# A change to a kernel

A Trainium2 kernel in Tile for eight cores. Each change is traced through the code before it is run; then its result is given, and at the end why.

## The inputs

From the reference program:

~~~python
kernel_name = 'mk_adaln_d1_jaxref_r4_d3448b'
~~~

The reference program's inputs, by name, type and shape, before any split over the cores:

~~~text
L0_attn_x: bfloat16 [2, 4096, 256]
L0_attn_f_in_proj: bfloat16 [1024, 256]
L0_attn_f_conv_w: bfloat16 [512, 1, 4]
L0_attn_f_conv_b: bfloat16 [512]
L0_attn_f_x_proj: bfloat16 [96, 512]
L0_attn_f_dt_w: bfloat16 [512, 64]
L0_attn_f_dt_b: bfloat16 [512]
L0_attn_f_A_log: bfloat16 [512, 16]
L0_attn_f_D: bfloat16 [512]
L0_attn_f_out_proj: bfloat16 [256, 512]
L0_attn_b_in_proj: bfloat16 [1024, 256]
L0_attn_b_conv_w: bfloat16 [512, 1, 4]
L0_attn_b_conv_b: bfloat16 [512]
L0_attn_b_x_proj: bfloat16 [96, 512]
L0_attn_b_dt_w: bfloat16 [512, 64]
L0_attn_b_dt_b: bfloat16 [512]
L0_attn_b_A_log: bfloat16 [512, 16]
L0_attn_b_D: bfloat16 [512]
L0_attn_b_out_proj: bfloat16 [256, 512]
L0_attn_ln_g: bfloat16 [256]
L0_attn_ln_b: bfloat16 [256]
L0_ffn_w1_w: bfloat16 [1024, 256]
L0_ffn_w1_s: bfloat16 [1024]
L0_ffn_w2_w: bfloat16 [1024, 256]
L0_ffn_w2_s: bfloat16 [1024]
L0_ffn_h1_w: bfloat16 [1024, 1024]
L0_ffn_h1_s: bfloat16 [1024]
L0_ffn_h2_w: bfloat16 [1024, 1024]
L0_ffn_h2_s: bfloat16 [1024]
L0_ffn_w3_w: bfloat16 [256, 1024]
L0_ffn_w3_s: bfloat16 [256]
L0_c: bfloat16 [2, 256]
L0_wmod: bfloat16 [256, 1536]
~~~

## The kernel

This version passes the check below.

~~~python
from concourse import mybir
import concourse.bass as bass
from concourse.kernels.custom_comms.mesh import tile_mesh_allgather_device, tile_mesh_alltoall_device
F = mybir.dt.float32
BF = mybir.dt.bfloat16
ACT = mybir.ActivationFunctionType
ALU = mybir.AluOpType
ALLC = ("core_a", "core_b", "hbm")
GROUPS = [list(range(8))]
EPS = 1e-5
NCH = 8
T = 512
def input_shard_spec():
    s = {
        "L0_attn_x": ("core_a", None, None),
        "L0_c": ("core_a", None),
        "L0_ffn_w3_w": (None, ALLC),
    }
    for n in ("w1", "w2", "h1", "h2"):
        s[f"L0_ffn_{n}_w"] = (ALLC, None)
        s[f"L0_ffn_{n}_s"] = (ALLC,)
    return s
def kernel(tc, ins, outs):
    nc = tc.nc
    V, S, G, PE, SP = nc.vector, nc.scalar, nc.gpsimd, nc.tensor, nc.sync
    ins = {k: v[(slice(None),) * len(v.shape)] for k, v in ins.items()}
    out = outs[0]
    x_in = ins["L0_attn_x"][0].rearrange("(n p) m -> n p m", p=128)
    pid_sp = SP.partition_id()
    dir_sp = (pid_sp // 2) % 2
    half_sp = pid_sp % 2
    k_sp = pid_sp % 4
    pid_v = V.partition_id()
    dir_v = (pid_v // 2) % 2
    pid_a = S.partition_id()
    dir_a = (pid_a // 2) % 2
    base_a = (pid_a // 4) * 4
    from contextlib import ExitStack
    es = ExitStack()
    with es:
        pool = lambda name, bufs, **k: es.enter_context(tc.tile_pool(name=name, bufs=bufs, **k))
        cst = pool("cst", 1)
        dram = pool("dram", 1, space=bass.MemoryType.DRAM)
        dramr = pool("dramr", 2, space=bass.MemoryType.DRAM)
        w1 = pool("w1", 1)
        w2 = pool("w2", 2)
        w3 = pool("w3", 3)
        w4 = pool("w4", 4)
        wa = pool("wa", 4)
        psd = pool("psd", 2, space=bass.MemoryType.PSUM)
        psy = pool("psy", 1, space=bass.MemoryType.PSUM)
        psg = pool("psg", 3, space=bass.MemoryType.PSUM)
        def gbank(name="pg"):
            return psg.tile([128, 512], F, name=name, tag="pg")
        xin = {}
        def load_x(c):
            xt = w2.tile([128, 4, 256], BF, name="xt")
            for k in range(4):
                ti = 4 * c + k
                SP.dma_start(out=xt[:, k, :], in_=x_in[bass.ds(dir_sp * (31 - 2 * ti) + ti, 1)].rearrange("n p m -> (n p) m"))
            xin[c] = xt
        load_x(0)
        def staged(name, shape):
            d = dram.tile([2] + shape, BF, name=f"st_{name}")
            for i, p in enumerate(("f", "b")):
                (SP if i == 0 else S).dma_start(out=d[i], in_=ins[f"L0_attn_{p}_{name}"])
            return d
        st_ip = staged("in_proj", [1024, 256])
        st_cw = staged("conv_w", [512, 1, 4])
        st_cb = staged("conv_b", [512])
        st_xp = staged("x_proj", [96, 512])
        st_dw = staged("dt_w", [512, 64])
        st_db = staged("dt_b", [512])
        st_al = staged("A_log", [512, 16])
        st_D = staged("D", [512])
        st_op = staged("out_proj", [256, 512])
        cT = cst.tile([128, 2], BF, name="cT")
        SP.dma_start(out=cT[:], in_=ins["L0_c"].rearrange("o (b p) -> p (o b)", p=128))
        wmod = cst.tile([128, 2, 1536], BF, name="wmod")
        S.dma_start(out=wmod[:], in_=ins["L0_wmod"].rearrange("(b p) e -> p b e", p=128))
        I = cst.tile([128, 128], BF, name="I")
        IJ = cst.tile([128, 2, 128], BF, name="IJ")
        P = cst.tile([128, 128], BF, name="P")
        mask = cst.tile([128, 32], BF, name="mask")
        G.memset(IJ[:], 1.0)
        G.affine_select(out=IJ[:, 0, :], in_=IJ[:, 0, :], compare_op=ALU.is_equal, fill=0.0, base=0, pattern=[[-1, 128]], channel_multiplier=1)
        G.affine_select(out=IJ[:, 1, :], in_=IJ[:, 1, :], compare_op=ALU.is_equal, fill=0.0, base=-127, pattern=[[1, 128]], channel_multiplier=1)
        V.tensor_copy(I[:], IJ[:, 0, :])
        V.tensor_copy(P[:], IJ[:, bass.ds(dir_v, 1), :].rearrange("p a b -> p (a b)"))
        J = IJ[:, 1, :]
        V.tensor_reduce(out=mask[:], in_=IJ[:, 0, :].rearrange("p (q j) -> p j q", q=4), op=ALU.max, axis=mybir.AxisListType.X)
        ipx = w3.tile([128, 4, 256], BF, name="ipx", tag="h")
        ipz = w3.tile([128, 2, 256], BF, name="ipz", tag="hc")
        ipd = st_ip[bass.ds(dir_sp, 1)].rearrange("a (h p) m -> (a p) h m", p=128)
        own = half_sp * 2
        oth = 2 - half_sp * 2
        SP.dma_start(out=ipx[:, 0:2, :], in_=ipd[:, bass.ds(own, 2), :])
        SP.dma_start(out=ipx[:, 2:4, :], in_=ipd[:, bass.ds(oth, 2), :])
        SP.dma_start(out=ipz[:], in_=ipd[:, bass.ds(own + 4, 2), :])
        cw = cst.tile([128, 4, 4], BF, name="cw")
        cwd = st_cw[bass.ds(dir_sp, 1)].rearrange("a (h p) o k -> (a p) h (o k)", p=128)
        SP.dma_start(out=cw[:, 0:2, :], in_=cwd[:, bass.ds(own, 2), :])
        SP.dma_start(out=cw[:, 2:4, :], in_=cwd[:, bass.ds(oth, 2), :])
        cb = cst.tile([128, 4, 1], BF, name="cb")
        cbd = st_cb[bass.ds(dir_sp, 1)].rearrange("a (h p o) -> (a p) h o", p=128, o=1)
        SP.dma_start(out=cb[:, 0:2, :], in_=cbd[:, bass.ds(own, 2), :])
        SP.dma_start(out=cb[:, 2:4, :], in_=cbd[:, bass.ds(oth, 2), :])
        xp = w3.tile([96, 4, 128], BF, name="xp", tag="hc")
        xpd = st_xp[bass.ds(dir_sp, 1)].rearrange("a r (h c) -> (a r) h c", c=128)
        SP.dma_start(out=xp[:, 0:2, :], in_=xpd[:, bass.ds(own, 2), :])
        SP.dma_start(out=xp[:, 2:4, :], in_=xpd[:, bass.ds(oth, 2), :])
        dw = cst.tile([128, 2, 64], BF, name="dw")
        SP.dma_start(out=dw[:], in_=st_dw[bass.ds(dir_sp, 1)].rearrange("a (h p) r -> (a p) h r", p=128)[:, bass.ds(own, 2), :])
        al = cst.tile([128, 2, 16], BF, name="al")
        SP.dma_start(out=al[:], in_=st_al[bass.ds(dir_sp, 1)].rearrange("a (h p) r -> (a p) h r", p=128)[:, bass.ds(own, 2), :])
        dbD = cst.tile([128, 2, 2, 1], BF, name="dbD")
        for i, d in enumerate((st_db, st_D)):
            SP.dma_start(out=dbD[:, i], in_=d[bass.ds(dir_sp, 1)].rearrange("a (h p o) -> (a p) h o", p=128, o=1)[:, bass.ds(own, 2), :])
        opw = w3.tile([128, 2, 256], BF, name="opw", tag="hc")
        opd = st_op[bass.ds(dir_sp, 1)].rearrange("a (b p) (h c) -> (a p) b h c", p=128, c=256)
        SP.dma_start(out=opw[:].rearrange("p b (o c) -> p b o c", o=1), in_=opd[:, :, bass.ds(half_sp, 1), :])
        csf = cst.tile([128, 2], F, name="csf")
        S.activation(csf[:], cT[:], ACT.Silu)
        csp = cst.tile([128, 3, 2], BF, name="csp")
        r1 = cst.tile([128, 2], F, name="r1")
        r2 = cst.tile([128, 2], F, name="r2")
        V.tensor_copy(csp[:, 0], csf[:])
        V.tensor_sub(r1[:], csf[:], csp[:, 0])
        V.tensor_copy(csp[:, 1], r1[:])
        V.tensor_sub(r2[:], r1[:], csp[:, 1])
        V.tensor_copy(csp[:, 2], r2[:])
        pm = gbank()
        for i, v in enumerate((1, 0, 4, 3)):
            for mb in range(2):
                n = 0
                for part in range(3):
                    for kb in range(2):
                        PE.matmul(pm[:, i * 2 + mb:i * 2 + mb + 1], wmod[:, kb, v * 256 + mb * 128:v * 256 + mb * 128 + 128], csp[:, part, kb:kb + 1], start=(n == 0), stop=(n == 5))
                        n += 1
        modp = cst.tile([128, 4, 2], F, name="modp")
        V.tensor_copy(modp[:].rearrange("p a b -> p (a b)"), pm[:, 0:8])
        V.tensor_scalar_add(modp[:, 0:3:2, :], modp[:, 0:3:2, :], 1.0)
        CA, SA, CB, SB = (lambda mb, i=i: modp[:, i, mb:mb + 1] for i in range(4))
        cwf = cst.tile([128, 16], F, name="cwf")
        V.tensor_copy(cwf[:], cw[:].rearrange("p a b -> p (a b)"))
        cbf = cst.tile([128, 4], F, name="cbf")
        V.tensor_copy(cbf[:], cb[:].rearrange("p a b -> p (a b)"))
        dbDf = cst.tile([128, 2, 2], F, name="dbDf")
        V.tensor_copy(dbDf[:], dbD[:].rearrange("p a b o -> p a (b o)"))
        dg = wa.tile([128, 16, 128], BF, name="dg", tag="a")
        for i in range(16):
            (V if i % 2 == 0 else V).tensor_scalar_mul(dg[:, i, :], I[:], cwf[:, i:i + 1])
        Wt = cst.tile([128, 4, 2, 512], BF, name="Wt")
        for tap in range(4):
            for mb in range(2):
                pw = gbank()
                for g in range(4):
                    PE.matmul(pw[:, g * 128:(g + 1) * 128], ipx[:, g, mb * 128:(mb + 1) * 128], dg[:, g * 4 + tap, :], start=True, stop=True)
                if mb == 0:
                    V.tensor_copy(Wt[:, tap, mb, :], pw[:])
                else:
                    S.copy(Wt[:, tap, mb, :], pw[:])
        Wz = cst.tile([128, 2, 256], BF, name="Wz")
        pw = gbank()
        for mb in range(2):
            for g in range(2):
                PE.matmul(pw[:, mb * 256 + g * 128:mb * 256 + (g + 1) * 128], ipz[:, g, mb * 128:(mb + 1) * 128], I[:], start=True, stop=True)
        V.tensor_copy(Wz[:].rearrange("p a b -> p (a b)"), pw[:])
        xpA = cst.tile([128, 4, 80], BF, name="xpA")
        xpB = cst.tile([128, 4, 16], BF, name="xpB")
        pw = gbank()
        pw4 = pw[:, 0:384].rearrange("p (g c) -> p g c", g=4)
        for g in range(4):
            PE.matmul(pw4[:, g, :], xp[:, g, :], I[0:96, 0:96], start=True, stop=True)
        V.tensor_copy(xpA[:, :, 0:64], pw4[:, :, 0:64])
        V.tensor_copy(xpA[:, :, 64:80], pw4[:, :, 80:96])
        V.tensor_copy(xpB[:], pw4[:, :, 64:80])
        dwT = cst.tile([64, 2, 128], BF, name="dwT")
        pw = gbank()
        for g in range(2):
            PE.matmul(pw[0:64, g * 128:(g + 1) * 128], dw[:, g, :], I[:], start=True, stop=True)
        V.tensor_copy(dwT[:].rearrange("p a b -> p (a b)"), pw[0:64, 0:256])
        opT = cst.tile([128, 2, 256], BF, name="opT")
        pw = gbank()
        for g in range(2):
            for mb in range(2):
                PE.matmul(pw[:, g * 256 + mb * 128:g * 256 + (mb + 1) * 128], opw[:, mb, g * 128:(g + 1) * 128], I[:], start=True, stop=True)
        V.tensor_copy(opT[:].rearrange("p a b -> p (a b)"), pw[:])
        Aneg = cst.tile([128, 32], F, name="Aneg")
        S.activation(Aneg[:], al[:].rearrange("p a b -> p (a b)"), ACT.Exp)
        V.tensor_scalar_mul(Aneg[:], Aneg[:], -1.0)
        dD = cst.tile([128, 2, 128], BF, name="dD")
        for g in range(2):
            V.tensor_scalar_mul(dD[:, g, :], I[:], dbDf[:, 1, g:g + 1])
        nh = cst.tile([128, 4], F, name="nh")
        G.memset(nh[:], -0.5)
        halo = cst.tile([128, 2, 3], BF, name="halo")
        G.memset(halo[:], 0.0)
        hl = cst.tile([128, 2, 16], F, name="hl")
        V.memset(hl[:], 0.0)
        send = cst.tile([128, 8, 256], BF, name="send")
        G.memset(send[:], 0.0)
        wown = cst.tile([128, 22 * 128], BF, name="wown", tag="ev")
        wall = cst.tile([128, 8, 22 * 128], BF, name="wall")
        modb = cst.tile([128, 4, 256], F, name="modb")
        def prep_ffn():
            wn = {}
            for n, cols in (("w1", 256), ("w2", 256), ("h1", 1024), ("h2", 1024)):
                t = (w2 if cols == 1024 else w1).tile([128, cols], BF, name=f"nat_{n}", tag={"w1": "xn2_0", "w2": "xn2_1"}.get(n, "hA"))
                SP.dma_start(out=t[:], in_=ins[f"L0_ffn_{n}_w"])
                s1 = cst.tile([128, 1], BF, name=f"s_{n}")
                SP.dma_start(out=s1[:], in_=ins[f"L0_ffn_{n}_s"].rearrange("(p o) -> p o", o=1))
                s1f = cst.tile([128, 1], F, name=f"sf_{n}")
                V.tensor_copy(s1f[:], s1[:])
                d = cst.tile([128, 128], BF, name=f"d_{n}")
                V.tensor_scalar_mul(d[:], I[:], s1f[:])
                wn[n] = (t, d)
            t3 = cst.tile([128, 2, 128], BF, name="nat_w3")
            SP.dma_start(out=t3[:], in_=ins["L0_ffn_w3_w"].rearrange("(b p) k -> p b k", p=128))
            s3 = cst.tile([128, 2], BF, name="s_w3")
            SP.dma_start(out=s3[:], in_=ins["L0_ffn_w3_s"].rearrange("(b p) -> p b", p=128))
            s3f = cst.tile([128, 2], F, name="sf_w3")
            V.tensor_copy(s3f[:], s3[:])
            d3 = cst.tile([128, 2, 128], BF, name="d_w3")
            for b in range(2):
                V.tensor_scalar_mul(d3[:, b, :], I[:], s3f[:, b:b + 1])
            blocks = []
            for n, nb in (("w1", 2), ("w2", 2), ("h1", 8), ("h2", 8)):
                t, d = wn[n]
                blocks += [(t[:, k * 128:(k + 1) * 128], d[:]) for k in range(nb)]
            blocks += [(t3[:, b, :], d3[:, b, :]) for b in range(2)]
            yield
            for i0 in range(0, 22, 4):
                bl = blocks[i0:i0 + 4]
                pw = gbank()
                for i, (l, r) in enumerate(bl):
                    PE.matmul(pw[:, i * 128:(i + 1) * 128], l, r, start=True, stop=True)
                yield
                S.copy(wown[:, i0 * 128:(i0 + len(bl)) * 128], pw[:, 0:len(bl) * 128])
            tile_mesh_allgather_device(tc, wall[:], wown[:], "R P F -> S P R F", replica_groups=GROUPS)
            yield
            csb = cst.tile([128, 3, 2, 128], BF, name="csb", tag="recv4")
            V.tensor_copy(csb[:], csp[:].unsqueeze(3).broadcast_to([128, 3, 2, 128]))
            lnt = w2.tile([128, 2, 256], BF, name="lnt", tag="th")
            for i, n in enumerate(("ln_g", "ln_b")):
                SP.dma_start(out=lnt[:, i, :], in_=ins[f"L0_attn_{n}"].rearrange("(o m) -> o m", o=1).broadcast_to([128, 256]))
            def bc(v):
                pw = gbank()
                n = 0
                for part in range(3):
                    for kb in range(2):
                        PE.matmul(pw[:, 0:256], csb[:, part, kb, :], wmod[:, kb, v * 256:(v + 1) * 256], start=(n == 0), stop=(n == 5))
                        n += 1
                return pw
            def gate(pw, dst):
                sg = w1.tile([128, 256], F, name="sg", tag="t2")
                ab = w2.tile([128, 256], F, name="ab", tag="x1_0")
                V.tensor_scalar(sg[:], pw[:, 0:256], 0.0, 2.0, ALU.is_ge, ALU.mult)
                V.tensor_scalar_add(sg[:], sg[:], -1.0)
                V.tensor_mul(ab[:], sg[:], pw[:, 0:256])
                V.scalar_tensor_tensor(dst, ab[:], 0.25, sg[:], ALU.max, ALU.mult)
            ga = w1.tile([128, 256], F, name="ga", tag="d2")
            pw = bc(2)
            yield
            gate(pw, ga[:])
            pw = bc(5)
            yield
            gate(pw, modb[:, 3, :])
            yield
            V.tensor_mul(modb[:, 0, :], ga[:], lnt[:, 0, :])
            pw = bc(1)
            yield
            V.scalar_tensor_tensor(modb[:, 1, :], pw[:, 0:256], 1.0, ga[:], ALU.add, ALU.mult)
            pw = bc(0)
            yield
            V.tensor_add(modb[:, 2, :], pw[:, 0:256], lnt[:, 1, :])
            V.tensor_mul(modb[:, 2, :], modb[:, 2, :], ga[:])
            yield
            for r in range(8):
                G.tensor_mul(wall[:, r, 20 * 128:22 * 128], wall[:, r, 20 * 128:22 * 128], modb[:, 3, :])
                yield
        ch = {}
        def rstd(var_ap, n, eps, name):
            ve = w2.tile([128, 4], F, name="ve_" + name)
            V.tensor_scalar_add(ve[:, 0:n], var_ap, eps)
            rs = w2.tile([128, 4], F, name="rs_" + name)
            G.tensor_tensor(rs[:, 0:n], ve[:, 0:n], nh[:, 0:n], ALU.pow)
            return rs
        def norm(c):
            xt = xin.pop(c)
            st = w2.tile([128, 4, 6], F, name="st")
            mv = w2.tile([128, 4, 2], F, name="mv")
            for k in range(4):
                V.bn_stats(st[:, k, :], xt[:, k, :])
                if k == 1:
                    yield
            for k in range(4):
                V.bn_aggr(mv[:, k, :], st[:, k, :])
            rs = rstd(mv[:, :, 1], 4, EPS, "p")
            yield
            xn = xns[c] = w1.tile([128, 4, 256], BF, name="xn")
            for k in range(4):
                V.tensor_scalar(xn[:, k, :], xt[:, k, :], mv[:, k, 0:1], rs[:, k:k + 1], ALU.subtract, ALU.mult)
            if c + 2 < NCH:
                load_x(c + 2)
            yield
        xns = {}
        def prologue(c):
            d = ch[c] = {}
            xn = xns.pop(c)
            hT = w1.tile([128, 2, 3 + T], BF, name="hT")
            G.tensor_copy(hT[:, :, 0:3], halo[:])
            pts = []
            for mb in range(2):
                pt = gbank()
                pts.append(pt)
                for k in range(4):
                    PE.matmul(pt[:, k * 128:(k + 1) * 128], xn[:, k, mb * 128:(mb + 1) * 128], P[:], start=True, stop=True)
            yield
            for mb in range(2):
                S.activation(hT[:, mb, 3:], pts[mb][:], ACT.Identity, bias=SA(mb), scale=CA(mb))
            xz = w2.tile([128, 6, T], BF, name="xz")
            xi, zs = d["xi"], d["zs"] = xz[:, 0:4, :], xz[:, 4:6, :]
            for g in range(4):
                pt = gbank()
                for tap in range(4):
                    for mb in range(2):
                        PE.matmul(pt[:], Wt[:, tap, mb, g * 128:(g + 1) * 128], hT[:, mb, tap:tap + T], start=(tap == 0 and mb == 0), stop=(tap == 3 and mb == 1), skip_group_check=True)
                    if tap == 1:
                        yield
                if g == 0:
                    G.tensor_copy(halo[:], hT[:, :, T:T + 3])
                yield
                S.activation(xz[:, g, :], pt[:], ACT.Identity, bias=cbf[:, g:g + 1])
            pts = []
            for g in range(2):
                pt = gbank()
                pts.append(pt)
                for mb in range(2):
                    PE.matmul(pt[:], Wz[:, mb, g * 128:(g + 1) * 128], hT[:, mb, 3:3 + T], start=(mb == 0), stop=(mb == 1))
            yield
            for g in range(2):
                S.copy(xz[:, 4 + g, :], pts[g][:])
            xzf = xz[:].rearrange("p a b -> p (a b)")
            S.activation(xzf, xzf, ACT.Silu)
            yield
            pt = gbank()
            for g in range(4):
                PE.matmul(pt[0:80, :], xpA[:, g, :], xi[:, g, :], start=(g == 0), stop=(g == 3))
            pt2 = gbank()
            pb = pt2[:, 0:128].rearrange("p (b s) -> p b s", s=16)
            for b in range(8):
                for par in range(2):
                    for g in range(4):
                        PE.matmul(pb[64 * par:64 * par + 64, b, :], xi[:, g, b::8], xpB[:, g, :], start=(g == 0), stop=(g == 3))
            yield
            dcs = w1.tile([80, T], BF, name="dcs")
            S.copy(dcs[:], pt[0:80, :])
            dc = d["dc"] = dramr.tile([16, T], BF, name="dcd")
            SP.dma_start(out=dc[:], in_=dcs[64:80, :])
            BT = w2.tile([128, 8, 8], BF, name="BT")
            pv = pt2[:, 0:128].rearrange("p (b pp r s) -> p b pp r s", b=8, pp=4, r=2)
            for par in range(2):
                V.tensor_copy(BT[64 * par:64 * par + 64].rearrange("p b (pp s) -> p b pp s", pp=4), pv[64 * par:64 * par + 64, :, :, par, :])
            dgB = d["dgB"] = w2.tile([128, 8, 32, 8], BF, name="dgB")
            half_dgB = lambda b0: G.tensor_mul(dgB[:, b0:b0 + 4], mask[:].unsqueeze(1).unsqueeze(3).broadcast_to([128, 4, 32, 8]), BT[:, b0:b0 + 4].unsqueeze(2).broadcast_to([128, 4, 32, 8]))
            half_dgB(0)
            pts = []
            for g in range(2):
                pt = gbank()
                pts.append(pt)
                PE.matmul(pt[:], dwT[:, g, :], dcs[0:64, :], start=True, stop=True)
            yield
            dt = d["dt"] = w2.tile([128, 2, T], BF, name="dt")
            for g in range(2):
                S.activation(dt[:, g, :], pts[g][:], ACT.Softplus, bias=dbDf[:, 0, g:g + 1])
            half_dgB(4)
            u = w1.tile([128, 2, T], BF, name="u")
            for g in range(2):
                V.tensor_mul(u[:, g, :], dt[:, g, :], xi[:, g, :])
            yield
            uT = d["uT"] = w2.tile([128, 2, 8, 128], BF, name="uT")
            for g in range(2):
                pts = []
                for b0 in range(0, 8, 4):
                    pt = gbank()
                    pts.append(pt)
                    for b in range(4):
                        for par in range(2):
                            PE.matmul(pt[64 * par:64 * par + 64, b * 128:(b + 1) * 128], u[:, g, b0 + b::8], I[:], start=True, stop=True)
                yield
                for i, b0 in enumerate((0, 4)):
                    S.copy(uT[:, g, b0:b0 + 4, :].rearrange("p a b -> p (a b)"), pts[i][:])
            yield
        recv = {}
        NP = 16 * NCH
        A_, PD_, H_, HC_, CQ_, YAC_ = {}, {}, {}, {}, {}, {}
        def idx(n):
            return n // 16, n % 8, (n // 8) % 2
        def e_cq(n):
            c, p, g = idx(n)
            t = CQ_[n] = w4.tile([128, 2, T], BF, name="Cq")
            SP.dma_start(out=t[:], in_=ch[c]["dc"][2 * p:2 * p + 2, :].unsqueeze(0).broadcast_to([128, 2, T]))
        def e_exp(n):
            c, p, g = idx(n)
            a = A_[n] = wa.tile([128, 2, T], F, name="a")
            for s in range(2):
                i = g * 16 + 2 * p + s
                S.activation(a[:, s, :], ch[c]["dt"][:, g, :], ACT.Exp, scale=Aneg[:, i:i + 1])
        def e_pd(n):
            c, p, g = idx(n)
            par, pp = p % 2, p // 2
            uT, dgB = ch[c]["uT"], ch[c]["dgB"]
            pd = PD_[n] = psd.tile([128, T, 2], F, name="pd")
            for b in range(8):
                for q in range(2):
                    r = 64 * par + 32 * q
                    PE.matmul(pd[:, q * 256 + b:(q + 1) * 256:8, :], uT[r:r + 32, g, b, :], dgB[r:r + 32, b, :, 2 * pp:2 * pp + 2], start=True, stop=True, skip_group_check=True)
        def e_scan(n):
            c, p, g = idx(n)
            h = H_[n] = w3.tile([128, 2, T], BF, name="h")
            a, pd = A_.pop(n), PD_.pop(n)
            for s in range(2):
                V.tensor_tensor_scan(h[:, s, :], a[:, s, :], pd[:, :, s], hl[:, g, 2 * p + s:2 * p + s + 1], ALU.mult, ALU.add)
        def e_hc(n):
            c, p, g = idx(n)
            h = H_.pop(n)
            hc = HC_[n] = w3.tile([128, 2, T], BF, name="hc")
            G.tensor_mul(hc[:], h[:], CQ_.pop(n)[:])
            if c + 1 < NCH:
                G.tensor_copy(hl[:, g, 2 * p:2 * p + 2], h[:, :, T - 1])
        def e_yac(n):
            c, p, g = idx(n)
            if p == 0:
                YAC_[c, g] = psy.tile([128, T], F, name="yac")
                PE.matmul(YAC_[c, g][:], dD[:, g, :], ch[c]["xi"][:, g, :], start=True, stop=False, skip_group_check=True)
            hc = HC_.pop(n)
            for s in range(2):
                PE.matmul(YAC_[c, g][:], I[:], hc[:, s, :], start=False, stop=(p == 7 and s == 1), skip_group_check=True)
        def post(c):
            zs = ch[c]["zs"]
            yg = w1.tile([128, 2, T], BF, name="yg")
            for g in range(2):
                V.tensor_mul(yg[:, g, :], YAC_[c, g][:], zs[:, g, :])
                yield
            snd = send
            for k in range(0, 4, 2):
                po = gbank()
                for kk in range(2):
                    for g in range(2):
                        PE.matmul(po[:, kk * 256:(kk + 1) * 256], yg[:, g, (k + kk) * 128:(k + kk + 1) * 128], opT[:, g, :], start=(g == 0), stop=(g == 1))
                yield
                for kk in range(2):
                    slot = base_a + (k + kk) + dir_a * (3 - 2 * (k + kk))
                    S.copy(snd[:, bass.ds(slot, 1), :].rearrange("p a b -> p (a b)"), po[:, kk * 256:(kk + 1) * 256])
            rv = recv[c] = cst.tile([128, 8, 256], BF, name=f"recv{c}", tag=f"recv{c if c < 5 else 8 - c}")
            tile_mesh_alltoall_device(tc, rv[:], snd[:], replica_groups=GROUPS)
            yield
        def ffn(c):
            js = (c, NCH - 1 - c)
            last = c == NCH - 1
            x1s, xn2s, pfs, xos, ths = [], [], [], [], []
            for ji, j in enumerate(js):
                xo = w2.tile([128, 256], BF, name="xo")
                xos.append(xo)
                SP.dma_start(out=xo[:], in_=x_in[bass.ds(k_sp + 4 * j, 1)].rearrange("n p m -> (n p) m"))
            yield
            for ji, j in enumerate(js):
                pf = gbank()
                rf, rb = recv[j], recv[NCH - 1 - j]
                for hh, (r_, M, sl) in enumerate(((rf, I[:], (0, 1, 4, 5)), (rb, J, (2, 3, 6, 7)))):
                    for n, s_ in enumerate(sl):
                        PE.matmul(pf[:, hh * 256:(hh + 1) * 256], M, r_[:, s_, :], start=(n == 0), stop=(n == 3))
                yield
                th = w2.tile([128, 512], BF, name="th")
                ths.append(th)
                S.activation(th[:], pf[:], ACT.Tanh, scale=0.5)
            def mixA(ji):
                xo, th = xos[ji], ths[ji]
                st = w2.tile([128, 2, 6], F, name="st2")
                mv = w2.tile([128, 2, 2], F, name="mv2")
                dd = w2.tile([128, 256], BF, name="dd")
                V.tensor_add(dd[:], th[:, 0:256], th[:, 256:512])
                V.bn_stats(st[:, 0, :], xo[:])
                V.bn_stats(st[:, 1, :], dd[:])
                for i in range(2):
                    V.bn_aggr(mv[:, i, :], st[:, i, :])
                ve = w2.tile([128, 2], F, name="ve2")
                V.tensor_scalar_add(ve[:, 0:1], mv[:, 0, 1:2], EPS)
                V.tensor_scalar_add(ve[:, 1:2], mv[:, 1, 1:2], 16 * EPS)
                rs = w2.tile([128, 2], F, name="rs2")
                G.tensor_tensor(rs[:], ve[:], nh[:, 0:2], ALU.pow)
                t3 = w2.tile([128, 256], BF, name="t3")
                G.tensor_add(t3[:], xo[:], modb[:, 2, :])
                mixd[ji] = (dd, mv, rs, t3)
            def mixB(ji):
                xo = xos[ji]
                dd, mv, rs, t3 = mixd[ji]
                t2 = w1.tile([128, 256], F, name="t2")
                V.scalar_tensor_tensor(t2[:], xo[:], mv[:, 0, 0:1], modb[:, 1, :], ALU.subtract, ALU.mult)
                V.scalar_tensor_tensor(t2[:], t2[:], rs[:, 0:1], t3[:], ALU.mult, ALU.add)
                d2 = w1.tile([128, 256], F, name="d2")
                V.scalar_tensor_tensor(d2[:], dd[:], mv[:, 1, 0:1], modb[:, 0, :], ALU.subtract, ALU.mult)
                x1 = w2.tile([128, 256], F, name="x1", tag=f"x1_{ji}")
                V.scalar_tensor_tensor(x1[:], d2[:], rs[:, 1:2], t2[:], ALU.mult, ALU.add)
                x1s.append(x1)
                st3 = w2.tile([128, 6], F, name="st3")
                mv3 = w2.tile([128, 2], F, name="mv3")
                V.bn_stats(st3[:], x1[:])
                V.bn_aggr(mv3[:], st3[:])
                mixd[ji] = (mv3, rstd(mv3[:, 1:2], 1, EPS, "f"))
            def mixC(ji):
                mv3, rs3 = mixd[ji]
                xn2 = w1.tile([128, 256], BF, name="xn2", tag=f"xn2_{ji}")
                V.tensor_scalar(xn2[:], x1s[ji][:], mv3[:, 0:1], rs3[:, 0:1], ALU.subtract, ALU.mult)
                xn2s.append(xn2)
            mixd = {}
            mixA(0)
            yield
            mixB(0)
            mixA(1)
            yield
            mixC(0)
            mixB(1)
            yield
            mixC(1)
            pt = gbank()
            for mb in range(2):
                for ji in range(2):
                    PE.matmul(pt[:, mb * 256 + ji * 128:mb * 256 + (ji + 1) * 128], xn2s[ji][:, mb * 128:(mb + 1) * 128], I[:], start=True, stop=True)
            yield
            h2 = w1.tile([128, 2, 256], BF, name="h2")
            for mb in range(2):
                V.tensor_scalar(h2[:, mb, :], pt[:, mb * 256:(mb + 1) * 256], CB(mb), SB(mb), ALU.mult, ALU.add)
            flat = lambda t, o: t[:, o:o + 2, :].rearrange("p a b -> p (a b)")
            hA = w2.tile([128, 8, 256], BF, name="hA", tag="hA")
            def l1(o, base):
                pt = gbank()
                for oo in range(2):
                    for k in range(2):
                        PE.matmul(pt[:, oo * 256:(oo + 1) * 256], wall[:, o + oo, (base + k) * 128:(base + k + 1) * 128], h2[:, k, :], start=(k == 0), stop=(k == 1))
                return pt
            if last:
                for o in range(0, 8, 2):
                    pa, pb = l1(o, 0), l1(o, 2)
                    S.activation(flat(hA, o), pa[:], ACT.Silu)
                    V.tensor_mul(flat(hA, o), flat(hA, o), pb[:])
            else:
                for o in range(0, 8, 2):
                    pt = l1(o, 0)
                    yield
                    S.copy(flat(hA, o), pt[:])
                hAf = hA[:].rearrange("p a b -> p (a b)")
                S.activation(hAf, hAf, ACT.Silu)
                yield
                for o in range(0, 8, 2):
                    pt = l1(o, 2)
                    yield
                    V.tensor_mul(flat(hA, o), flat(hA, o), pt[:])
            for base in (4, 12):
                hB = w2.tile([128, 8, 256], BF, name="hB", tag="hA")
                def lh(o):
                    pt = gbank()
                    for oo in range(2):
                        for k in range(8):
                            PE.matmul(pt[:, oo * 256:(oo + 1) * 256], wall[:, o + oo, (base + k) * 128:(base + k + 1) * 128], hA[:, k, :], start=(k == 0), stop=(k == 7))
                    return pt
                if last:
                    for o in range(0, 8, 2):
                        pt = lh(o)
                        S.activation(flat(hB, o), pt[:], ACT.Gelu)
                else:
                    for o in range(0, 8, 2):
                        pt = lh(o)
                        yield
                        S.copy(flat(hB, o), pt[:])
                    hBf = hB[:].rearrange("p a b -> p (a b)")
                    S.activation(hBf, hBf, ACT.Gelu)
                    yield
                hA = hB
            y = w1.tile([128, 2, 256], BF, name="y")
            pt = gbank()
            for ji in range(2):
                for k in range(8):
                    PE.matmul(pt[:, ji * 256:(ji + 1) * 256], hA[:, k, ji * 128:(ji + 1) * 128], wall[:, k, 20 * 128:22 * 128], start=(k == 0), stop=(k == 7))
            yield
            for ji in range(2):
                V.tensor_add(y[:, ji, :], pt[:, ji * 256:(ji + 1) * 256], x1s[ji][:])
            ev = cst.tile([128, 8, 512], BF, name="ev", tag="ev")
            tile_mesh_allgather_device(tc, ev[:], y[:].rearrange("p a b -> p (a b)"), "R P F -> S P R F", replica_groups=GROUPS)
            yield
            for b in range(2):
                for ji, j in enumerate(js):
                    SP.dma_start(out=out[b, 512 * j:512 * (j + 1), :].rearrange("(k p) m -> p k m", p=128), in_=ev[:, 4 * b:4 * b + 4, ji * 256:(ji + 1) * 256])
            yield
        def run(g):
            for _ in g:
                pass
        NORM = [-7, -5, -3]
        PRO = [-1, 0, 1, 2, 3, 4, 5, 6, 7, 8, 9, 10, 11, 12, 13, 14, 15]
        POST = [-7, 1, 2, 3, 4]
        FFN = [1, 8, 9, 10, 11, 12, 13, 14, 14, 15, 15, 16, 17, 17, 18, 18, 19, 20, 21, 22, 23, 24, 25, 26, 27, 28, 29, 30, 36]
        FFN7 = [1, 8, 9, 10, 11, 11, 12, 12, 13, 13, 13, 14, 14, 14, 15, 15, 15, 16, 16, 16, 16, 16, 17, 17, 17, 17, 17, 18, 18, 19, 24]
        PREP = [3, 5, 6, 8, 10, 13, 14, 15, 19, 21, 22, 24, 26, 29, 30, 35, 37, 38, 40, 42, 45, 46, 47, 48]
        sched = {}
        def plan(g, base, slots):
            for x in slots:
                sched.setdefault(base + x, []).append(g)
        M = mybir.EngineType
        with tc.manual_schedule(engines={M.Activation, M.PE, M.DVE, M.Pool}):
            load_x(1)
            run(norm(0))
            run(prologue(0))
            run(norm(1))
            for c in range(NCH):
                base = 16 * c
                if c > 0:
                    plan(post(c - 1), base, POST)
                if c + 1 < NCH:
                    g_ = prologue(c + 1)
                    if c == 0:
                        next(g_)
                    plan(g_, base, PRO[1:] if c == 0 else PRO)
                if c + 2 < NCH:
                    plan(norm(c + 2), base + 16, NORM)
                if c >= 5:
                    plan(ffn(c - 1), base, FFN if c < 7 else FFN7)
            plan(prep_ffn(), 0, PREP)
            fin = post(NCH - 1)
            plan(fin, NP, POST[:1])
            for n in range(3):
                e_cq(n)
            e_exp(0)
            e_exp(1)
            e_pd(0)
            for i in range(NP):
                if i + 1 < NP:
                    e_pd(i + 1)
                if i >= 2:
                    e_yac(i - 2)
                e_scan(i)
                e_hc(i)
                if i + 3 < NP:
                    e_cq(i + 3)
                for g_ in sched.pop(i, []):
                    next(g_, None)
                if i + 2 < NP:
                    e_exp(i + 2)
            e_yac(NP - 2)
            e_yac(NP - 1)
            run(fin)
            for k in sorted(sched):
                for g_ in sched[k]:
                    next(g_, None)
            run(ffn(NCH - 1))
~~~

## The check

Each version is built for the chip and then run in the instruction-level simulator with its race detector on. The run must end, and the outputs must be finite and agree with the reference within bounds. A version can fail by a data race, a semaphore race, a deadlock, NaN or inf, wrong values, a read of memory that it has not written, or a refusal by the build. The simulator fills memory that was never written with NaN and refuses most reads of bytes that still belong to an earlier tile. Tile gives a tile its slot at its first write; tiles of one tag take their slots in the order in which the code first writes them, while other ready work may be reordered; a deadlock over slots is found when the kernel is built. The race detector takes semaphore waits and drains, with what follows from them, as order. Queue order serves between TensorE's matmuls and transposes, except in the row-tile case below; on another engine it does not order a compute instruction's write after an earlier compute instruction's read, whatever the distance. It also counts as data races, when nothing orders them, two engines on one PSUM bank and 32-partition quadrant, reads included; two matmuls from different row tiles of one tiling mode into one bank and quadrant; and two Pool instructions in which different Q7 cores both read or both write the same 16 partitions, the cores being counted from each operand's start partition. A wait on an engine's compute instruction covers its earlier compute instructions. Most reads of SBUF or PSUM bytes last written under another tensor's name are refused, padding included.

## Change 1, to the kernel above

~~~diff
--- before.py
+++ after.py
@@ -59,25 +59,41 @@
                 ti = 4 * c + k
                 SP.dma_start(out=xt[:, k, :], in_=x_in[bass.ds(dir_sp * (31 - 2 * ti) + ti, 1)].rearrange("n p m -> (n p) m"))
             xin[c] = xt
+        cT = cst.tile([128, 2], BF, name="cT")
+        wmod = cst.tile([128, 2, 1536], BF, name="wmod")
+        stg = cst.tile([128, 8, 22 * 128], BF, name="stg", tag="wall")
+        sf = stg[:].rearrange("p a b -> p (a b)")
+        s_ip = sf[:, 0:4096].rearrange("p (k m) -> p k m", m=256)
+        s_op = sf[:, 4096:6144].rearrange("p (d h b c) -> p d h b c", d=2, h=2, b=2)
+        s_xp = sf[:, 6144:7168].rearrange("p (k c) -> p k c", c=128)
+        s_dw = sf[:, 7168:7680].rearrange("p (k r) -> p k r", r=64)
+        s_al = sf[:, 7680:7808].rearrange("p (k r) -> p k r", r=16)
+        s_cw = sf[:, 7808:7840].rearrange("p (k r) -> p k r", r=4)
+        s_cb = sf[:, 7840:7848].rearrange("p (k r) -> p k r", r=1)
+        s_db = sf[:, 7848:7856].rearrange("p (k r) -> p k r", r=1)
+        s_D = sf[:, 7856:7864].rearrange("p (k r) -> p k r", r=1)
+        W = lambda n, i: ins[f"L0_attn_{'fb'[i]}_{n}"]
+        SP.dma_start(out=cT[:], in_=ins["L0_c"].rearrange("o (b p) -> p (o b)", p=128))
+        for i in range(2):
+            S.dma_start(out=s_ip[:, 8 * i:8 * i + 4, :], in_=W("in_proj", i)[0:512, :].rearrange("(h p) m -> p h m", p=128))
+        SP.dma_start(out=wmod[:], in_=ins["L0_wmod"].rearrange("(b p) e -> p b e", p=128))
+        for i in range(2):
+            S.dma_start(out=s_cw[:, 4 * i:4 * i + 4, :], in_=W("conv_w", i).rearrange("(h p) o k -> p h (o k)", p=128))
         load_x(0)
-        def staged(name, shape):
-            d = dram.tile([2] + shape, BF, name=f"st_{name}")
-            for i, p in enumerate(("f", "b")):
-                (SP if i == 0 else S).dma_start(out=d[i], in_=ins[f"L0_attn_{p}_{name}"])
-            return d
-        st_ip = staged("in_proj", [1024, 256])
-        st_cw = staged("conv_w", [512, 1, 4])
-        st_cb = staged("conv_b", [512])
-        st_xp = staged("x_proj", [96, 512])
-        st_dw = staged("dt_w", [512, 64])
-        st_db = staged("dt_b", [512])
-        st_al = staged("A_log", [512, 16])
-        st_D = staged("D", [512])
-        st_op = staged("out_proj", [256, 512])
-        cT = cst.tile([128, 2], BF, name="cT")
-        SP.dma_start(out=cT[:], in_=ins["L0_c"].rearrange("o (b p) -> p (o b)", p=128))
-        wmod = cst.tile([128, 2, 1536], BF, name="wmod")
-        S.dma_start(out=wmod[:], in_=ins["L0_wmod"].rearrange("(b p) e -> p b e", p=128))
+        for i in range(2):
+            S.dma_start(out=s_xp[0:96, 4 * i:4 * i + 4, :], in_=W("x_proj", i).rearrange("r (h c) -> r h c", c=128))
+            SP.dma_start(out=s_ip[:, 8 * i + 4:8 * i + 8, :], in_=W("in_proj", i)[512:1024, :].rearrange("(h p) m -> p h m", p=128))
+        for i in range(2):
+            S.dma_start(out=s_cb[:, 4 * i:4 * i + 4, :], in_=W("conv_b", i).rearrange("(h p o) -> p h o", p=128, o=1))
+            SP.dma_start(out=s_dw[:, 4 * i:4 * i + 4, :], in_=W("dt_w", i).rearrange("(h p) r -> p h r", p=128))
+        for i in range(2):
+            S.dma_start(out=s_db[:, 4 * i:4 * i + 4, :], in_=W("dt_b", i).rearrange("(h p o) -> p h o", p=128, o=1))
+            SP.dma_start(out=s_al[:, 4 * i:4 * i + 4, :], in_=W("A_log", i).rearrange("(h p) r -> p h r", p=128))
+            SP.dma_start(out=s_D[:, 4 * i:4 * i + 4, :], in_=W("D", i).rearrange("(h p o) -> p h o", p=128, o=1))
+        load_x(1)
+        for i in range(2):
+            for b in range(2):
+                SP.dma_start(out=s_op[:, i, :, b, :], in_=W("out_proj", i)[128 * b:128 * b + 128, :].rearrange("p (h c) -> p h c", c=256))
         I = cst.tile([128, 128], BF, name="I")
         IJ = cst.tile([128, 2, 128], BF, name="IJ")
         P = cst.tile([128, 128], BF, name="P")
@@ -89,36 +105,19 @@
         V.tensor_copy(P[:], IJ[:, bass.ds(dir_v, 1), :].rearrange("p a b -> p (a b)"))
         J = IJ[:, 1, :]
         V.tensor_reduce(out=mask[:], in_=IJ[:, 0, :].rearrange("p (q j) -> p j q", q=4), op=ALU.max, axis=mybir.AxisListType.X)
+        half_v = pid_v % 2
         ipx = w3.tile([128, 4, 256], BF, name="ipx", tag="h")
         ipz = w3.tile([128, 2, 256], BF, name="ipz", tag="hc")
-        ipd = st_ip[bass.ds(dir_sp, 1)].rearrange("a (h p) m -> (a p) h m", p=128)
-        own = half_sp * 2
-        oth = 2 - half_sp * 2
-        SP.dma_start(out=ipx[:, 0:2, :], in_=ipd[:, bass.ds(own, 2), :])
-        SP.dma_start(out=ipx[:, 2:4, :], in_=ipd[:, bass.ds(oth, 2), :])
-        SP.dma_start(out=ipz[:], in_=ipd[:, bass.ds(own + 4, 2), :])
-        cw = cst.tile([128, 4, 4], BF, name="cw")
-        cwd = st_cw[bass.ds(dir_sp, 1)].rearrange("a (h p) o k -> (a p) h (o k)", p=128)
-        SP.dma_start(out=cw[:, 0:2, :], in_=cwd[:, bass.ds(own, 2), :])
-        SP.dma_start(out=cw[:, 2:4, :], in_=cwd[:, bass.ds(oth, 2), :])
-        cb = cst.tile([128, 4, 1], BF, name="cb")
-        cbd = st_cb[bass.ds(dir_sp, 1)].rearrange("a (h p o) -> (a p) h o", p=128, o=1)
-        SP.dma_start(out=cb[:, 0:2, :], in_=cbd[:, bass.ds(own, 2), :])
-        SP.dma_start(out=cb[:, 2:4, :], in_=cbd[:, bass.ds(oth, 2), :])
         xp = w3.tile([96, 4, 128], BF, name="xp", tag="hc")
-        xpd = st_xp[bass.ds(dir_sp, 1)].rearrange("a r (h c) -> (a r) h c", c=128)
-        SP.dma_start(out=xp[:, 0:2, :], in_=xpd[:, bass.ds(own, 2), :])
-        SP.dma_start(out=xp[:, 2:4, :], in_=xpd[:, bass.ds(oth, 2), :])
         dw = cst.tile([128, 2, 64], BF, name="dw")
-        SP.dma_start(out=dw[:], in_=st_dw[bass.ds(dir_sp, 1)].rearrange("a (h p) r -> (a p) h r", p=128)[:, bass.ds(own, 2), :])
         al = cst.tile([128, 2, 16], BF, name="al")
-        SP.dma_start(out=al[:], in_=st_al[bass.ds(dir_sp, 1)].rearrange("a (h p) r -> (a p) h r", p=128)[:, bass.ds(own, 2), :])
-        dbD = cst.tile([128, 2, 2, 1], BF, name="dbD")
-        for i, d in enumerate((st_db, st_D)):
-            SP.dma_start(out=dbD[:, i], in_=d[bass.ds(dir_sp, 1)].rearrange("a (h p o) -> (a p) h o", p=128, o=1)[:, bass.ds(own, 2), :])
-        opw = w3.tile([128, 2, 256], BF, name="opw", tag="hc")
-        opd = st_op[bass.ds(dir_sp, 1)].rearrange("a (b p) (h c) -> (a p) b h c", p=128, c=256)
-        SP.dma_start(out=opw[:].rearrange("p b (o c) -> p b o c", o=1), in_=opd[:, :, bass.ds(half_sp, 1), :])
+        opw = w3.tile([128, 512], BF, name="opw", tag="hc")
+        o4 = dir_v * 4 + half_v * 2
+        r4 = dir_v * 4 + 2 - half_v * 2
+        o8 = dir_v * 8 + half_v * 2
+        r8 = dir_v * 8 + 2 - half_v * 2
+        own4 = bass.ds(o4, 2)
+        oth4 = bass.ds(r4, 2)
         csf = cst.tile([128, 2], F, name="csf")
         S.activation(csf[:], cT[:], ACT.Silu)
         csp = cst.tile([128, 3, 2], BF, name="csp")
@@ -142,14 +141,26 @@
         V.tensor_scalar_add(modp[:, 0:3:2, :], modp[:, 0:3:2, :], 1.0)
         CA, SA, CB, SB = (lambda mb, i=i: modp[:, i, mb:mb + 1] for i in range(4))
         cwf = cst.tile([128, 16], F, name="cwf")
-        V.tensor_copy(cwf[:], cw[:].rearrange("p a b -> p (a b)"))
-        cbf = cst.tile([128, 4], F, name="cbf")
-        V.tensor_copy(cbf[:], cb[:].rearrange("p a b -> p (a b)"))
-        dbDf = cst.tile([128, 2, 2], F, name="dbDf")
-        V.tensor_copy(dbDf[:], dbD[:].rearrange("p a b o -> p a (b o)"))
+        cw3 = cwf[:].rearrange("p (k r) -> p k r", r=4)
+        V.tensor_copy(cw3[:, 0:2], s_cw[:, own4, :])
+        V.tensor_copy(cw3[:, 2:4], s_cw[:, oth4, :])
+        V.tensor_copy(ipx[:, 0:2], s_ip[:, bass.ds(o8, 2), :])
+        V.tensor_copy(ipx[:, 2:4], s_ip[:, bass.ds(r8, 2), :])
         dg = wa.tile([128, 16, 128], BF, name="dg", tag="a")
         for i in range(16):
-            (V if i % 2 == 0 else V).tensor_scalar_mul(dg[:, i, :], I[:], cwf[:, i:i + 1])
+            (V if i % 4 else G).tensor_scalar_mul(dg[:, i, :], I[:], cwf[:, i:i + 1])
+        V.tensor_copy(xp[:, 0:2], s_xp[0:96, own4, :])
+        V.tensor_copy(xp[:, 2:4], s_xp[0:96, oth4, :])
+        V.tensor_copy(ipz[:], s_ip[:, bass.ds(o8 + 4, 2), :])
+        cbf = cst.tile([128, 4], F, name="cbf")
+        V.tensor_copy(cbf[:, 0:2].unsqueeze(2), s_cb[:, own4, :])
+        V.tensor_copy(cbf[:, 2:4].unsqueeze(2), s_cb[:, oth4, :])
+        V.tensor_copy(dw[:], s_dw[:, own4, :])
+        dbDf = cst.tile([128, 2, 2], F, name="dbDf")
+        V.tensor_copy(dbDf[:, 0, :].unsqueeze(2), s_db[:, own4, :])
+        V.tensor_copy(dbDf[:, 1, :].unsqueeze(2), s_D[:, own4, :])
+        V.tensor_copy(al[:], s_al[:, own4, :])
+        V.tensor_copy(opw[:].unsqueeze(1), s_op.rearrange("p d h b c -> p (d h) (b c)")[:, bass.ds(dir_v * 2 + half_v, 1), :])
         Wt = cst.tile([128, 4, 2, 512], BF, name="Wt")
         for tap in range(4):
             for mb in range(2):
@@ -166,15 +177,12 @@
             for g in range(2):
                 PE.matmul(pw[:, mb * 256 + g * 128:mb * 256 + (g + 1) * 128], ipz[:, g, mb * 128:(mb + 1) * 128], I[:], start=True, stop=True)
         V.tensor_copy(Wz[:].rearrange("p a b -> p (a b)"), pw[:])
-        xpA = cst.tile([128, 4, 80], BF, name="xpA")
-        xpB = cst.tile([128, 4, 16], BF, name="xpB")
+        xpA = cst.tile([128, 4, 96], BF, name="xpA")
         pw = gbank()
         pw4 = pw[:, 0:384].rearrange("p (g c) -> p g c", g=4)
         for g in range(4):
             PE.matmul(pw4[:, g, :], xp[:, g, :], I[0:96, 0:96], start=True, stop=True)
-        V.tensor_copy(xpA[:, :, 0:64], pw4[:, :, 0:64])
-        V.tensor_copy(xpA[:, :, 64:80], pw4[:, :, 80:96])
-        V.tensor_copy(xpB[:], pw4[:, :, 64:80])
+        V.tensor_copy(xpA[:], pw4)
         dwT = cst.tile([64, 2, 128], BF, name="dwT")
         pw = gbank()
         for g in range(2):
@@ -184,7 +192,7 @@
         pw = gbank()
         for g in range(2):
             for mb in range(2):
-                PE.matmul(pw[:, g * 256 + mb * 128:g * 256 + (mb + 1) * 128], opw[:, mb, g * 128:(g + 1) * 128], I[:], start=True, stop=True)
+                PE.matmul(pw[:, g * 256 + mb * 128:g * 256 + (mb + 1) * 128], opw[:, mb * 256 + g * 128:mb * 256 + (g + 1) * 128], I[:], start=True, stop=True)
         V.tensor_copy(opT[:].rearrange("p a b -> p (a b)"), pw[:])
         Aneg = cst.tile([128, 32], F, name="Aneg")
         S.activation(Aneg[:], al[:].rearrange("p a b -> p (a b)"), ACT.Exp)
@@ -331,7 +339,7 @@
                 if g == 0:
                     G.tensor_copy(halo[:], hT[:, :, T:T + 3])
                 yield
-                S.activation(xz[:, g, :], pt[:], ACT.Identity, bias=cbf[:, g:g + 1])
+                S.activation(xz[:, g, :], pt[:], ACT.Silu if c == 0 else ACT.Identity, bias=cbf[:, g:g + 1])
             pts = []
             for g in range(2):
                 pt = gbank()
@@ -339,25 +347,37 @@
                 for mb in range(2):
                     PE.matmul(pt[:], Wz[:, mb, g * 128:(g + 1) * 128], hT[:, mb, 3:3 + T], start=(mb == 0), stop=(mb == 1))
             yield
-            for g in range(2):
-                S.copy(xz[:, 4 + g, :], pts[g][:])
-            xzf = xz[:].rearrange("p a b -> p (a b)")
-            S.activation(xzf, xzf, ACT.Silu)
+            if c == 0:
+                for g in range(2):
+                    S.activation(xz[:, 4 + g, :], pts[g][:], ACT.Silu)
+            else:
+                for g in range(2):
+                    S.copy(xz[:, 4 + g, :], pts[g][:])
+                xzf = xz[:].rearrange("p a b -> p (a b)")
+                S.activation(xzf, xzf, ACT.Silu)
             yield
             pt = gbank()
             for g in range(4):
-                PE.matmul(pt[0:80, :], xpA[:, g, :], xi[:, g, :], start=(g == 0), stop=(g == 3))
+                PE.matmul(pt[0:96, :], xpA[:, g, :], xi[:, g, :], start=(g == 0), stop=(g == 3))
+            yield
+            dcs = w1.tile([96, T], BF, name="dcs")
+            S.copy(dcs[:], pt[0:96, :])
+            dc = d["dc"] = dramr.tile([16, T], BF, name="dcd")
+            SP.dma_start(out=dc[:], in_=dcs[80:96, :])
+            pts = []
+            for g in range(2):
+                pt = gbank()
+                pts.append(pt)
+                PE.matmul(pt[:], dwT[:, g, :], dcs[0:64, :], start=True, stop=True)
             pt2 = gbank()
             pb = pt2[:, 0:128].rearrange("p (b s) -> p b s", s=16)
             for b in range(8):
                 for par in range(2):
-                    for g in range(4):
-                        PE.matmul(pb[64 * par:64 * par + 64, b, :], xi[:, g, b::8], xpB[:, g, :], start=(g == 0), stop=(g == 3))
-            yield
-            dcs = w1.tile([80, T], BF, name="dcs")
-            S.copy(dcs[:], pt[0:80, :])
-            dc = d["dc"] = dramr.tile([16, T], BF, name="dcd")
-            SP.dma_start(out=dc[:], in_=dcs[64:80, :])
+                    PE.matmul(pb[64 * par:64 * par + 64, b, :], dcs[64:80, b::8], I[64:80, 64:80], start=True, stop=True)
+            yield
+            dt = d["dt"] = w2.tile([128, 2, T], BF, name="dt")
+            for g in range(2):
+                S.activation(dt[:, g, :], pts[g][:], ACT.Softplus, bias=dbDf[:, 0, g:g + 1])
             BT = w2.tile([128, 8, 8], BF, name="BT")
             pv = pt2[:, 0:128].rearrange("p (b pp r s) -> p b pp r s", b=8, pp=4, r=2)
             for par in range(2):
@@ -365,20 +385,11 @@
             dgB = d["dgB"] = w2.tile([128, 8, 32, 8], BF, name="dgB")
             half_dgB = lambda b0: G.tensor_mul(dgB[:, b0:b0 + 4], mask[:].unsqueeze(1).unsqueeze(3).broadcast_to([128, 4, 32, 8]), BT[:, b0:b0 + 4].unsqueeze(2).broadcast_to([128, 4, 32, 8]))
             half_dgB(0)
-            pts = []
-            for g in range(2):
-                pt = gbank()
-                pts.append(pt)
-                PE.matmul(pt[:], dwT[:, g, :], dcs[0:64, :], start=True, stop=True)
-            yield
-            dt = d["dt"] = w2.tile([128, 2, T], BF, name="dt")
-            for g in range(2):
-                S.activation(dt[:, g, :], pts[g][:], ACT.Softplus, bias=dbDf[:, 0, g:g + 1])
-            half_dgB(4)
             u = w1.tile([128, 2, T], BF, name="u")
             for g in range(2):
                 V.tensor_mul(u[:, g, :], dt[:, g, :], xi[:, g, :])
             yield
+            half_dgB(4)
             uT = d["uT"] = w2.tile([128, 2, 8, 128], BF, name="uT")
             for g in range(2):
                 pts = []
@@ -559,21 +570,21 @@
                     V.tensor_mul(flat(hA, o), flat(hA, o), pt[:])
             for base in (4, 12):
                 hB = w2.tile([128, 8, 256], BF, name="hB", tag="hA")
-                def lh(o):
+                def lh(pt, o, oo):
+                    for k in range(8):
+                        PE.matmul(pt[:, oo * 256:(oo + 1) * 256], wall[:, o + oo, (base + k) * 128:(base + k + 1) * 128], hA[:, k, :], start=(k == 0), stop=(k == 7), skip_group_check=True)
+                for o in range(0, 8, 2):
                     pt = gbank()
-                    for oo in range(2):
-                        for k in range(8):
-                            PE.matmul(pt[:, oo * 256:(oo + 1) * 256], wall[:, o + oo, (base + k) * 128:(base + k + 1) * 128], hA[:, k, :], start=(k == 0), stop=(k == 7))
-                    return pt
-                if last:
-                    for o in range(0, 8, 2):
-                        pt = lh(o)
+                    lh(pt, o, 0)
+                    if not last:
+                        yield
+                    lh(pt, o, 1)
+                    if last:
                         S.activation(flat(hB, o), pt[:], ACT.Gelu)
-                else:
-                    for o in range(0, 8, 2):
-                        pt = lh(o)
+                    else:
                         yield
                         S.copy(flat(hB, o), pt[:])
+                if not last:
                     hBf = hB[:].rearrange("p a b -> p (a b)")
                     S.activation(hBf, hBf, ACT.Gelu)
                     yield
@@ -599,8 +610,9 @@
         NORM = [-7, -5, -3]
         PRO = [-1, 0, 1, 2, 3, 4, 5, 6, 7, 8, 9, 10, 11, 12, 13, 14, 15]
         POST = [-7, 1, 2, 3, 4]
-        FFN = [1, 8, 9, 10, 11, 12, 13, 14, 14, 15, 15, 16, 17, 17, 18, 18, 19, 20, 21, 22, 23, 24, 25, 26, 27, 28, 29, 30, 36]
-        FFN7 = [1, 8, 9, 10, 11, 11, 12, 12, 13, 13, 13, 14, 14, 14, 15, 15, 15, 16, 16, 16, 16, 16, 17, 17, 17, 17, 17, 18, 18, 19, 24]
+        POST7 = [-7, 1, 2, 2, 3]
+        FFN = [1, 7, 8, 9, 10, 11, 12, 13, 14, 14, 15, 16, 17, 17, 18, 18, 19, 20, 21, 22, 23, 24, 25, 25, 26, 27, 27, 28, 28, 28, 29, 29, 29, 30, 31, 32, 38]
+        FFN7 = [1, 6, 7, 7, 8, 9, 10, 10, 11, 11, 11, 12, 12, 12, 12, 12, 13, 13, 13, 13, 14, 14, 15, 15, 16, 17, 17, 17, 17, 17, 17, 17, 17, 18, 18, 19, 24]
         PREP = [3, 5, 6, 8, 10, 13, 14, 15, 19, 21, 22, 24, 26, 29, 30, 35, 37, 38, 40, 42, 45, 46, 47, 48]
         sched = {}
         def plan(g, base, slots):
@@ -608,19 +620,19 @@
                 sched.setdefault(base + x, []).append(g)
         M = mybir.EngineType
         with tc.manual_schedule(engines={M.Activation, M.PE, M.DVE, M.Pool}):
-            load_x(1)
             run(norm(0))
-            run(prologue(0))
+            p0 = prologue(0)
+            next(p0)
             run(norm(1))
+            for _ in range(15):
+                next(p0)
+            plan(p0, 1, [0])
             for c in range(NCH):
                 base = 16 * c
                 if c > 0:
-                    plan(post(c - 1), base, POST)
+                    plan(post(c - 1), base, POST if c < 7 else POST7)
                 if c + 1 < NCH:
-                    g_ = prologue(c + 1)
-                    if c == 0:
-                        next(g_)
-                    plan(g_, base, PRO[1:] if c == 0 else PRO)
+                    plan(prologue(c + 1), base, PRO if c else [0] + PRO[1:])
                 if c + 2 < NCH:
                     plan(norm(c + 2), base + 16, NORM)
                 if c >= 5:
~~~

### Trace

1. The hunks in order.
 - Staging: DRAM `staged` tiles become `stg` (`cst`, tag `wall`, 22528 bf16 per partition). `cT`, `wmod` and both `load_x` calls move.
 - Selection: `ipx`, `ipz`, `xp`, `dw`, `al`, `opw`, `cwf`, `cbf`, `dbDf` are filled by DVE copies with register offsets (`o4, r4, o8, r8`; `dir_v * 2 + half_v` for `opw`). Pool takes every fourth `dg`.
 - `xpA` grows to 96 columns and `xpB` goes. `opw` indexing is flattened.
 - Prologue: chunk 0 uses direct Silu. `dcs` has 96 rows, B comes from `dcs[64:80]` through `I`, and three `pg` banks are filled in one segment.
 - FFN: each `lh` bank is filled in two halves, with a yield between in the non-last `ffn` (tags `pg`, `hA`).
 - Tables: `POST7`, new `FFN` and `FFN7`, and the start of the loop.

2. Staging offsets. `s_ip` has 16 blocks; the largest `o8 + 4` is 8+2+4 = 14, and two blocks end at 16. `r4 = dir_v * 4 + 2 - half_v * 2` lies between 0 and 6. `s_D` ends at 7864, below 22528. `s_xp` is written and read on rows 0:96 only. `s_op` as (d h)(b c) has strides 512 and 1, so `opw[:, mb * 256 + g * 128 ...]` equals the old `opw[:, mb, g*128 ...]`. All read parts have a DMA writer under the name `stg`.

3. Does `stg` clash with `wall`? Both use one slot of `cst`. `wall` is first written by the allgather in `prep_ffn`, after the DVE copies that read `stg`, none of which depends on `wall`. The slot changes hands without a cycle.

4. New operands. `G.tensor_scalar_mul(dg[:, i, :], I[:], cwf[:, i:i + 1])` uses SBUF only, so Pool's lack of PSUM access is no obstacle. The `hc` tag carries `xp`, `ipz`, `opw` in three slots. The B matmul has K=16 at row 64, with `I[64:80, 64:80]` at the same rows and outputs at partitions 0 and 64. All sixteen share one row tile, so the two-row-tile collision that the Trainium skill's PSUM page describes is not formed. Values: B is rounded to bf16 in `dcs`, and the identity product is exact, so `BT` is the former bf16 value. C now sits in rows 80:96, which is what the `dc` DMA reads.

5. Numbering of the non-last `ffn` segments by its yields.
 - 0 is `xo`; 1 and 2 fill `pf`; 3–5 mix; 6 is the `xn2` matmul; 7 is `h2` and the first `l1`.
 - 8 is the first `S.copy(flat(hA, o), pt[:])`; 11 ends with Silu; 12–15 are the second `l1` set.
 - 16 starts base 4. 18 is the first write of that `hB` (call it hB4); 23 is its last `lh`; 24 is Gelu.
 - 25 and 26 are base 12, o=0. 27 is the first write of the second `hB` (hB12). 31 and 32 are o=6, the last reads of hB4. 33 is Gelu, 34 is `y`, 35 the gather, 36 the output.
 That is 37 segments. The new `FFN` has 37 entries, which agrees; `FFN7` has 37 more-than-covered by one spare final 24.

6. Bank question: can prologue segment 12, with three `pg` banks, stall against a half-filled `lh` bank? Chunk 6, offset 11: ffn(4) at entry 27 runs segments 25 and 26, so its bank is complete. The prologue takes two banks and waits for the third until ffn(4)'s `S.copy` at offset 12, which ACT can reach. At offset 12 ffn(4) runs 27, 28, 29 before prologue segment 13. The o=2 bank then waits for `pt2`, released by the DVE `BT` copies, which do not wait for ACT's copy of o=2. Tight, but it advances.

7. Slot question for tag `hA` (`w2`, two slots) between ffn(4) and ffn(5). hB12 of ffn(4) is first written at 80+28 = 108. `hA` of ffn(5) is first written at entry 8 = 14, so 96+14 = 110. hB4 of ffn(4) had its last read at 80+29 = 109. By 110 one slot is free, so this pair closes.

8. The same question between ffn(5) (base 96, `FFN`) and ffn(6) (base 112, `FFN7`).
 - ffn(5) `hA`: last read is segment 23, entry 25, iteration 121.
 - ffn(5) hB4: first written at 117; last read in segment 32, entry 29, iteration 125.
 - ffn(5) hB12: first written in segment 27, entry 28, iteration 124.
 - ffn(6) `hA`: `FFN7` begins 1, 6, 7, 7, 8, 9, 10, 10, 11, so segment 8 is at 112+11 = 123.
 So ffn(6)'s `hA` is first written one iteration before ffn(5)'s hB12 and takes the slot freed by ffn(5)'s `hA`. At 124 both slots are held: one by hB4, one by ffn(6)'s `hA`.

9. Can hB12 get a slot later? ACT is in the manual schedule, so its order is fixed: `S.copy(flat(hB, o), pt[:])` of segment 27 stands and waits.
 - For hB4 to be released, PE must finish the base-12 `lh` for o=2, 4 and 6, since each reads `hA[:, k, :]`, which is hB4.
 - Three `pg` banks exist. One holds o=0, whose copy is the blocked one. One holds ffn(6)'s `l1(6, 0)` from segment 10 at 123, whose `S.copy` (segment 11, iteration 124) stands behind the blocked copy on ACT. The third takes o=2.
 - The o=4 bank of segment 29 has no slot until one of these is read, and all three readers are `S.copy` on ACT at or after the blocked one.
 - For ffn(6)'s `hA` to be released, its base-4 `lh` at 125 to 127 must run, behind the blocked PE matmuls.
 The wait is circular: ACT waits for PE through `hA`, and PE waits for ACT through `pg`.

10. Was this present before? In the old tables ffn(5)'s hB12 was first written in old segment 22 at 96+25 = 121, and ffn(6)'s `hA` in segment 8 at 112+13 = 125. hB12 came first, so the cycle is new with the tables and the split.

11. Remaining places. `POST7` issues the all-to-all of chunk 6 at 115, before ffn(6) reads `recv[6]` at 118. `prologue(0)` has 17 segments: one `next`, fifteen more, and one planned at slot 1, ahead of the chunk's second-half `uT` use at pair 8, issued at iteration 7.

12. Weighing. Staging, selection and the B path hold. The `hA` cycle of steps 8 and 9 depends only on fixed engine orders, two slots and three banks, so every schedule meets it, at build time. The forecast is a slot deadlock.

Verdict before the run: it deadlocks (chance of passing: 4 in 100).

### Result

The version deadlocked.

~~~text
concourse.bass_interp.DeadlockException: Deadlock detected!
Tile hB_6464 (needed by I-6529, InstTensorCopy from kernel.py::586) is waiting for a slot of tag 'hA' of pool 'w2' (bufs=2); all of that tag's slots are held by hA_6429, hB_6041.
Tile pg_6548 (needed by I-6549, InstMatmult from kernel.py::575) is waiting for a slot of tag 'pg' (without tag= or offset=, a tile's tag is its name) of pool 'psg' (bufs=3); all of that tag's slots are held by pg_6465, pg_6495, pg_6530.
If the tiles on a line above must be live at the same time, raise bufs= for their tag or give some of them another tag.
Core 0, ins I-6547, InstTensorCopy from kernel.py::586 deadlocked waiting for instruction I-6529, InstTensorCopy from kernel.py::586 to start in instruction I-6547
Core 0, ins I-6550, InstMatmult from kernel.py::575 deadlocked waiting for instruction I-6549, InstMatmult from kernel.py::575 to start in instruction I-6550
Core 0, ins I-6551, InstMatmult from kernel.py::575 deadlocked waiting for instruction I-6550, InstMatmult from kernel.py::575 to start in instruction I-6551
Core 0, ins I-6557, InstTensorCopy from kernel.py::563 deadlocked waiting for instruction I-6547, InstTensorCopy from kernel.py::586 to start in instruction I-6557
Core 0, ins I-6558, InstActivation from kernel.py::565 deadlocked waiting for instruction I-6557, InstTensorCopy fro
~~~

## Trying a fix

Steps 8 and 9 found it: I-6529 needs hB_6464, the base-12 tile of ffn(5), while hA_6429 of ffn(6) and hB_6041 hold tag hA. pg_6548 waits behind it. FFN7 must start segment 8 after iteration 125's reads, and likewise segment 18 after segment 34 at 127.

~~~diff
--- before.py
+++ after.py
@@ -613,5 +613,5 @@
         POST7 = [-7, 1, 2, 2, 3]
         FFN = [1, 7, 8, 9, 10, 11, 12, 13, 14, 14, 15, 16, 17, 17, 18, 18, 19, 20, 21, 22, 23, 24, 25, 25, 26, 27, 27, 28, 28, 28, 29, 29, 29, 30, 31, 32, 38]
-        FFN7 = [1, 6, 7, 7, 8, 9, 10, 10, 11, 11, 11, 12, 12, 12, 12, 12, 13, 13, 13, 13, 14, 14, 15, 15, 16, 17, 17, 17, 17, 17, 17, 17, 17, 18, 18, 19, 24]
+        FFN7 = [1, 6, 7, 7, 8, 9, 10, 10, 13, 13, 13, 14, 14, 14, 14, 14, 15, 15, 15, 15, 15, 15, 16, 16, 16, 17, 17, 17, 17, 17, 17, 17, 17, 18, 18, 19, 24]
         PREP = [3, 5, 6, 8, 10, 13, 14, 15, 19, 21, 22, 24, 26, 29, 30, 35, 37, 38, 40, 42, 45, 46, 47, 48]
         sched = {}
~~~

ffn(5) is planned first, so at 125 its segment 32 precedes the first hA write of ffn(6), and at 127 its y matmuls precede the next hB write. From 118 to 127 the two generators hold at most one pg bank each between segments, leaving one for post(7) after the loop. The table keeps 37 entries and no memory is added. A value fault or race hidden by the failed build remains possible. Chance of passing: 83 in 100.

The patched version passed the check.

The pass confirms that the new order of `hA` tiles lets the build finish. The patch cures the fault for the check and was not run on a chip. It gives up some overlap of ffn(6) with ffn(5); the second inversion, at segment 18, was never run alone. The first try says "FFN7 must start segment 8 after" the reads at 125; an earlier table for ffn(5) could serve too.

## Why change 1 failed

The check's rule decides: the `w2` tag `hA` has two slots, and Tile gives a slot at the first write, in code order. Before the change the tables themselves protected these lines: ffn(5)'s second `hB` came at 121, ffn(6)'s `hA` at 125. The patch instead keeps ffn(5) in place and moves ffn(6)'s `hA` behind the last read of ffn(5)'s first `hB`.

On a chip. The build stops while the instructions are being ordered, so no program exists and nothing reaches a chip.

The trace in hindsight. Steps 8 and 9 decided it, and the message and the pass agree with them.

Step 5 is false where it says `FFN7` is "more-than-covered by one spare final 24". The table has exactly 37 entries for 37 segments, and the 24 drives segment 36, the output DMAs. The finding does not depend on it.

Steps 8 to 10 stop at the first inversion. In the failing table ffn(6)'s segment 18, the first write of its first `hB`, stood at 112+13 = 125, before ffn(5)'s segment 34 at 127, the last read of its second `hB`. The patched version moves it to 127, behind that segment.

The patched version leaves the staging, the B path and the step 6 bank order unchanged, so its pass closes those doubts for the simulator.

To carry over. When a slot table or an added yield shifts overlapping FFN generators, list each `hA`-tag tile's first-write and last-read iteration across consecutive generators. Where a first write finds both slots held, check that the last reads which free one of them do not themselves wait for that write, through the fixed order of an engine or through the three `pg` banks. Comparing first writes alone is not enough: the failing table's segment 18 came after ffn(5)'s second `hB` was first written, yet before its last read.
